# Attention software pipeline: loops aligned to head pairs on four engines, with the ScalarE probability copy and VectorE output accumulation reordered

A Trainium2 kernel in raw Bass, reviewed for correctness before it was run.

## The reference

~~~python
import numpy as np
import jax
import jax.numpy as jnp
def _softmax(x, axis=-1):
    return jax.nn.softmax(x, axis=axis)
def _gelu(x):
    return jax.nn.gelu(x, approximate=True)
def _silu(x):
    return jax.nn.silu(x)
def _sigmoid(x):
    return jax.nn.sigmoid(x)
def _layernorm(x, axis=-1, eps=1e-05):
    m = jnp.mean(x, axis=axis, keepdims=True)
    v = jnp.var(x, axis=axis, keepdims=True)
    return (x - m) / jnp.sqrt(v + eps)
def _scatter_add(tgt, idx, src, axis=0):
    return tgt.at[idx].add(src)
def _segment_sum(src, seg, n):
    return jax.ops.segment_sum(src, seg, n)
kernel_name = 'mk_decoder_postln_d1_seqx_r8_bb624a'
def setup_inputs(seed: int=0):
    np.random.seed(seed)
    _w = jnp.asarray
    def _rec_inputs():
        import jax
        import jax.numpy as jnp
        _rk = jax.random.key(seed)
        x = 0.000341 + 1 * jax.random.normal(jax.random.fold_in(_rk, 1), (8, 128, 256), jnp.float32)
        _lenS = 128 - jax.random.randint(jax.random.fold_in(_rk, 7), (8,), 0, max(1, 128 // 4) + 1, jnp.int32)
        _lenS2 = 128 - jax.random.randint(jax.random.fold_in(_rk, 8), (8,), 0, max(1, 128 // 4) + 1, jnp.int32)
        _ctx_2048P = jax.random.normal(jax.random.fold_in(_rk, 11), (8, 16, 256), jnp.float32)
        _ctx_2048c = jax.random.dirichlet(jax.random.fold_in(_rk, 511), 0.3 * jnp.ones((16,), jnp.float32), (8, 128))
        _ctx_2048t = jnp.einsum('bsk,bkd->bsd', _ctx_2048c, _ctx_2048P)
        _ctx_2048t = _ctx_2048t * jax.lax.rsqrt(jnp.mean(jnp.square(_ctx_2048t)) + 1e-12) * 0.953939
        ctx_2048 = -1.47943e-05 + 1.00017 * (_ctx_2048t + 0.3 * jax.random.normal(jax.random.fold_in(_rk, 611), (8, 128, 256), jnp.float32))
        return (x, ctx_2048)
    x, ctx_2048 = _rec_inputs()
    def _L0_attn_setup():
        import jax, jax.numpy as jnp
        import numpy as np
        import math
        B, L, D = (2, 256, 256)
        H, DH = (16, 128)
        R = 16
        WIN = 64
        EPS = 1e-06
        def _lora_proj(h, Wb, A, Bm, scale):
            return h @ Wb.T + h @ A.T @ Bm.T * scale
        def _rope_freqs(seq_len, d_head):
            half = d_head // 2
            theta = 1.0 / 10000.0 ** (jnp.arange(half, dtype=jnp.float32) / half)
            freqs = jnp.arange(seq_len, dtype=jnp.float32)[:, None] * theta[None, :]
            emb = jnp.concatenate([freqs, freqs], axis=-1)
            return (jnp.cos(emb), jnp.sin(emb))
        def _apply_rope(x, cos, sin):
            half = x.shape[-1] // 2
            x1, x2 = (x[..., :half], x[..., half:])
            rotated = jnp.concatenate([-x2, x1], axis=-1)
            return x * cos[None, None] + rotated * sin[None, None]
        key = jax.random.key(seed)
        ks = jax.random.split(key, 16)
        def rn(k, shape, s=1.0):
            return jax.random.normal(k, shape, dtype=jnp.float32) * s
        d_in_std = 1.0 / math.sqrt(D)
        return {'x': rn(ks[0], (B, L, D)), 'norm_w': jnp.ones((D,), jnp.float32), 'wq': rn(ks[1], (H * DH, D), d_in_std), 'wk': rn(ks[2], (H * DH, D), d_in_std), 'wv': rn(ks[3], (H * DH, D), d_in_std), 'wo': rn(ks[4], (D, H * DH), d_in_std), 'qA': rn(ks[5], (R, D), 0.02), 'qB': rn(ks[6], (H * DH, R), 0.02), 'kA': rn(ks[7], (R, D), 0.02), 'kB': rn(ks[8], (H * DH, R), 0.02), 'vA': rn(ks[9], (R, D), 0.02), 'vB': rn(ks[10], (H * DH, R), 0.02), 'oA': rn(ks[11], (R, H * DH), 0.02), 'oB': rn(ks[12], (D, R), 0.02)}
    _L0_attn_all = _L0_attn_setup()
    _L0_attn_in = {k: v for k, v in _L0_attn_all.items() if k in ('norm_w', 'wq', 'wk', 'wv', 'wo', 'qA', 'qB', 'kA', 'kB', 'vA', 'vB', 'oA', 'oB')}
    del _L0_attn_all
    def _L0_xattn_setup():
        import jax, jax.numpy as jnp
        import numpy as np
        def _wkv(time_decay, time_first, k, v):
            w = -jnp.exp(time_decay)
            u = time_first
            B, T, C = k.shape
            aa = jnp.zeros((B, C), dtype=k.dtype)
            bb = jnp.zeros((B, C), dtype=k.dtype)
            pp = jnp.full((B, C), -1e+38, dtype=k.dtype)
            def step(carry, kv_t):
                aa, bb, pp = carry
                kt, vt = kv_t
                ww = u + kt
                q = jnp.maximum(pp, ww)
                e1 = jnp.exp(pp - q)
                e2 = jnp.exp(ww - q)
                y_t = (e1 * aa + e2 * vt) / (e1 * bb + e2)
                ww2 = pp + w
                q2 = jnp.maximum(ww2, kt)
                e1b = jnp.exp(ww2 - q2)
                e2b = jnp.exp(kt - q2)
                new_carry = (e1b * aa + e2b * vt, e1b * bb + e2b, q2)
                return (new_carry, y_t)
            ks = jnp.transpose(k, (1, 0, 2))
            vs = jnp.transpose(v, (1, 0, 2))
            _, ys = jax.lax.scan(step, (aa, bb, pp), (ks, vs))
            return jnp.transpose(ys, (1, 0, 2))
        key = jax.random.key(seed)
        k1, k2, k3, k4 = jax.random.split(key, 4)
        B, T, C = (8, 128, 256)
        return {'batch_size': B, 'seq_len': T, 'embedding_dim': C, 'time_decay': jax.random.normal(k1, (C,), dtype=jnp.float32), 'time_first': jax.random.normal(k2, (C,), dtype=jnp.float32), 'k': jax.random.normal(k3, (B, T, C), dtype=jnp.float32), 'v': jax.random.normal(k4, (B, T, C), dtype=jnp.float32)}
    _L0_xattn_all = _L0_xattn_setup()
    _L0_xattn_in = {k: v for k, v in _L0_xattn_all.items() if k in ('time_decay', 'time_first')}
    del _L0_xattn_all
    def _L0_ffn_setup():
        import jax, jax.numpy as jnp
        import numpy as np
        HIDDEN = 256
        INTER = 1024
        COMPRESSION = 128.9
        def _n_ctrl(out_size, in_size):
            return max(16, int(out_size * in_size / COMPRESSION))
        def _catmull_rom_grid(n_ctrl, n_samples):
            t = np.linspace(0.0, n_ctrl - 1.0, n_samples, dtype=np.float64)
            i = np.clip(np.floor(t).astype(np.int64), 0, n_ctrl - 2)
            f = (t - i).astype(np.float32)
            idx = np.stack([np.clip(i + k, 0, n_ctrl - 1) for k in (-1, 0, 1, 2)], axis=0)
            return (jnp.asarray(idx.astype(np.int32)), jnp.asarray(f))
        def spline_reconstruct(control_points, out_size, in_size):
            n = out_size * in_size
            idx, f = _catmull_rom_grid(control_points.shape[0], n)
            p0, p1, p2, p3 = (control_points[idx[0]], control_points[idx[1]], control_points[idx[2]], control_points[idx[3]])
            f2 = f * f
            f3 = f2 * f
            w = 0.5 * (2.0 * p1 + (p2 - p0) * f + (2.0 * p0 - 5.0 * p1 + 4.0 * p2 - p3) * f2 + (3.0 * p1 - p0 - 3.0 * p2 + p3) * f3)
            return w.reshape(out_size, in_size)
        key = jax.random.key(seed)
        k0, k1, k2, k3 = jax.random.split(key, 4)
        hidden_states = jax.random.normal(k0, (4, 256, HIDDEN), dtype=jnp.float32)
        gate_cp = jax.random.normal(k1, (_n_ctrl(INTER, HIDDEN),), dtype=jnp.float32) * 0.02
        up_cp = jax.random.normal(k2, (_n_ctrl(INTER, HIDDEN),), dtype=jnp.float32) * 0.02
        down_cp = jax.random.normal(k3, (_n_ctrl(HIDDEN, INTER),), dtype=jnp.float32) * 0.02
        return {'hidden_states': hidden_states, 'gate_cp': gate_cp, 'up_cp': up_cp, 'down_cp': down_cp}
    _L0_ffn_all = _L0_ffn_setup()
    _L0_ffn_in = {k: v for k, v in _L0_ffn_all.items() if k in ('gate_cp', 'up_cp', 'down_cp')}
    del _L0_ffn_all
    return {'x': x, 'ctx_2048': ctx_2048, 'L0_attn_norm_w': _L0_attn_in['norm_w'], 'L0_attn_wq': _L0_attn_in['wq'], 'L0_attn_wk': _L0_attn_in['wk'], 'L0_attn_wv': _L0_attn_in['wv'], 'L0_attn_wo': _L0_attn_in['wo'], 'L0_attn_qA': _L0_attn_in['qA'], 'L0_attn_qB': _L0_attn_in['qB'], 'L0_attn_kA': _L0_attn_in['kA'], 'L0_attn_kB': _L0_attn_in['kB'], 'L0_attn_vA': _L0_attn_in['vA'], 'L0_attn_vB': _L0_attn_in['vB'], 'L0_attn_oA': _L0_attn_in['oA'], 'L0_attn_oB': _L0_attn_in['oB'], 'L0_xattn_time_decay': _L0_xattn_in['time_decay'], 'L0_xattn_time_first': _L0_xattn_in['time_first'], 'L0_ffn_gate_cp': _L0_ffn_in['gate_cp'], 'L0_ffn_up_cp': _L0_ffn_in['up_cp'], 'L0_ffn_down_cp': _L0_ffn_in['down_cp']}
def reference(x, ctx_2048, L0_attn_norm_w, L0_attn_wq, L0_attn_wk, L0_attn_wv, L0_attn_wo, L0_attn_qA, L0_attn_qB, L0_attn_kA, L0_attn_kB, L0_attn_vA, L0_attn_vB, L0_attn_oA, L0_attn_oB, L0_xattn_time_decay, L0_xattn_time_first, L0_ffn_gate_cp, L0_ffn_up_cp, L0_ffn_down_cp):
    import jax
    import jax.numpy as jnp
    def _L0_attn_ref(x, norm_w, wq, wk, wv, wo, qA, qB, kA, kB, vA, vB, oA, oB):
        import jax, jax.numpy as jnp
        import numpy as np
        import math
        B, L, D = (2, 256, 256)
        H, DH = (16, 128)
        R = 16
        WIN = 64
        EPS = 1e-06
        def _lora_proj(h, Wb, A, Bm, scale):
            return h @ Wb.T + h @ A.T @ Bm.T * scale
        def _rope_freqs(seq_len, d_head):
            half = d_head // 2
            theta = 1.0 / 10000.0 ** (jnp.arange(half, dtype=jnp.float32) / half)
            freqs = jnp.arange(seq_len, dtype=jnp.float32)[:, None] * theta[None, :]
            emb = jnp.concatenate([freqs, freqs], axis=-1)
            return (jnp.cos(emb), jnp.sin(emb))
        def _apply_rope(x, cos, sin):
            half = x.shape[-1] // 2
            x1, x2 = (x[..., :half], x[..., half:])
            rotated = jnp.concatenate([-x2, x1], axis=-1)
            return x * cos[None, None] + rotated * sin[None, None]
        lora_scale = 1.0 / qA.shape[0]
        residual = x
        h = x * jax.lax.rsqrt(jnp.mean(x * x, axis=-1, keepdims=True) + EPS) * norm_w
        Q = _lora_proj(h, wq, qA, qB, lora_scale)
        K = _lora_proj(h, wk, kA, kB, lora_scale)
        V = _lora_proj(h, wv, vA, vB, lora_scale)
        b, l, _ = x.shape
        Q = Q.reshape(b, l, H, DH).transpose(0, 2, 1, 3)
        K = K.reshape(b, l, H, DH).transpose(0, 2, 1, 3)
        V = V.reshape(b, l, H, DH).transpose(0, 2, 1, 3)
        cos, sin = _rope_freqs(l, DH)
        Q = _apply_rope(Q, cos, sin)
        K = _apply_rope(K, cos, sin)
        i = jnp.arange(l)[:, None]
        j = jnp.arange(l)[None, :]
        valid = (j <= i) & (j >= i - WIN + 1)
        mask = jnp.where(valid, 0.0, -jnp.inf).astype(x.dtype)
        scores = jnp.einsum('bhqd,bhkd->bhqk', Q, K) / math.sqrt(DH)
        attn = jax.nn.softmax(scores + mask[None, None], axis=-1)
        out = jnp.einsum('bhqk,bhkd->bhqd', attn, V)
        out = out.transpose(0, 2, 1, 3).reshape(b, l, H * DH)
        out = _lora_proj(out, wo, oA, oB, lora_scale)
        return residual + out
    def _L0_xattn_ref(batch_size, seq_len, embedding_dim, time_decay, time_first, k, v):
        import jax, jax.numpy as jnp
        import numpy as np
        def _wkv(time_decay, time_first, k, v):
            w = -jnp.exp(time_decay)
            u = time_first
            B, T, C = k.shape
            aa = jnp.zeros((B, C), dtype=k.dtype)
            bb = jnp.zeros((B, C), dtype=k.dtype)
            pp = jnp.full((B, C), -1e+38, dtype=k.dtype)
            def step(carry, kv_t):
                aa, bb, pp = carry
                kt, vt = kv_t
                ww = u + kt
                q = jnp.maximum(pp, ww)
                e1 = jnp.exp(pp - q)
                e2 = jnp.exp(ww - q)
                y_t = (e1 * aa + e2 * vt) / (e1 * bb + e2)
                ww2 = pp + w
                q2 = jnp.maximum(ww2, kt)
                e1b = jnp.exp(ww2 - q2)
                e2b = jnp.exp(kt - q2)
                new_carry = (e1b * aa + e2b * vt, e1b * bb + e2b, q2)
                return (new_carry, y_t)
            ks = jnp.transpose(k, (1, 0, 2))
            vs = jnp.transpose(v, (1, 0, 2))
            _, ys = jax.lax.scan(step, (aa, bb, pp), (ks, vs))
            return jnp.transpose(ys, (1, 0, 2))
        assert seq_len <= 128
        return _wkv(time_decay, time_first, k, v)
    def _L0_ffn_ref(hidden_states, gate_cp, up_cp, down_cp):
        import jax, jax.numpy as jnp
        import numpy as np
        HIDDEN = 256
        INTER = 1024
        COMPRESSION = 128.9
        def _n_ctrl(out_size, in_size):
            return max(16, int(out_size * in_size / COMPRESSION))
        def _catmull_rom_grid(n_ctrl, n_samples):
            t = np.linspace(0.0, n_ctrl - 1.0, n_samples, dtype=np.float64)
            i = np.clip(np.floor(t).astype(np.int64), 0, n_ctrl - 2)
            f = (t - i).astype(np.float32)
            idx = np.stack([np.clip(i + k, 0, n_ctrl - 1) for k in (-1, 0, 1, 2)], axis=0)
            return (jnp.asarray(idx.astype(np.int32)), jnp.asarray(f))
        def spline_reconstruct(control_points, out_size, in_size):
            n = out_size * in_size
            idx, f = _catmull_rom_grid(control_points.shape[0], n)
            p0, p1, p2, p3 = (control_points[idx[0]], control_points[idx[1]], control_points[idx[2]], control_points[idx[3]])
            f2 = f * f
            f3 = f2 * f
            w = 0.5 * (2.0 * p1 + (p2 - p0) * f + (2.0 * p0 - 5.0 * p1 + 4.0 * p2 - p3) * f2 + (3.0 * p1 - p0 - 3.0 * p2 + p3) * f3)
            return w.reshape(out_size, in_size)
        gate_w = spline_reconstruct(gate_cp, INTER, HIDDEN)
        up_w = spline_reconstruct(up_cp, INTER, HIDDEN)
        down_w = spline_reconstruct(down_cp, HIDDEN, INTER)
        gate = jnp.einsum('bsh,ih->bsi', hidden_states, gate_w)
        up = jnp.einsum('bsh,ih->bsi', hidden_states, up_w)
        inter = jax.nn.silu(gate) * up
        return jnp.einsum('bsi,hi->bsh', inter, down_w)
    x = _layernorm(x + _L0_attn_ref(x, L0_attn_norm_w, L0_attn_wq, L0_attn_wk, L0_attn_wv, L0_attn_wo, L0_attn_qA, L0_attn_qB, L0_attn_kA, L0_attn_kB, L0_attn_vA, L0_attn_vB, L0_attn_oA, L0_attn_oB), axis=-1)
    x = _layernorm(x + _L0_xattn_ref(8, 128, 256, L0_xattn_time_decay, L0_xattn_time_first, x, ctx_2048), axis=-1)
    x = _layernorm(x + _L0_ffn_ref(x, L0_ffn_gate_cp, L0_ffn_up_cp, L0_ffn_down_cp), axis=-1)
    return x
_drawn_inputs = setup_inputs
def setup_inputs(seed=0):
    import zlib
    import numpy as np
    out = dict(_drawn_inputs(seed))
    spreads = {'L0_attn_norm_w': (1.0, 0.2)}
    factors = {'L0_attn_qA': 8.0,
     'L0_attn_qB': 8.0,
     'L0_attn_kA': 8.0,
     'L0_attn_kB': 8.0,
     'L0_attn_vA': 8.0,
     'L0_attn_vB': 8.0,
     'L0_attn_oA': 8.0,
     'L0_attn_oB': 8.0,
     'L0_ffn_up_cp': 2.955,
     'L0_ffn_down_cp': 3.13}
    for name, (base, spread) in spreads.items():
        noise = np.random.default_rng([zlib.crc32(name.encode()), seed]).standard_normal(out[name].shape)
        drawn = base * np.exp(spread * noise) if base else spread * noise
        out[name] = jnp.asarray(drawn.astype(out[name].dtype))
    for name, factor in factors.items():
        out[name] = (out[name] * factor).astype(out[name].dtype)
    return out
~~~

## The kernel before

This version passed the check below.

Parts that the change does not touch are left out, as marked.

~~~python
from contextlib import ExitStack
import concourse.bass as bass
from concourse import mybir
F32 = mybir.dt.float32
F32R = mybir.dt.float32r
BF16 = mybir.dt.bfloat16
I32 = mybir.dt.int32
ALU = mybir.AluOpType
ACT = mybir.ActivationFunctionType
AX = mybir.AxisListType
P = 128
B, T, D = 8, 128, 256
H, DH = 16, 128
RANK = 16
WINDOW = 64
INTER = 1024
PAIRS = H // 2
GROUPS = 2
GB = B // GROUPS
GT = GB * T
DC = D // P
UNITS = PAIRS * GROUPS * 2
IB = INTER // P
CHUNK = 256
COLUMNS = D * INTER // P
RMS_EPS = 1e-6
LN_EPS = 1e-5
LORA_SCALE = 1.0 / RANK
NO_STATE = -1e38
FORGET = -2e38
MASKED = -3e38
RING = 4
# ... lines 33 to 36 left out
PAIR_BLOCKS = 19
FIRST_BLOCKS = 5
BLK_Q = [BLK_Q0, BLK_Q1, BLK_Q2, BLK_Q3]
BLK_K = [BLK_K0, BLK_K1, BLK_K2, BLK_K3]
MID = {BLK_Q0: 0, BLK_K0: 1, BLK_Q1: 2, BLK_K1: 3, BLK_Q2: 4, BLK_K2: 5, BLK_GEN: 6, BLK_GEN + 1: 7,
       BLK_GEN + 2: 8, BLK_Q3: 9, BLK_K3: 10}
PAIR_MIDS = 11
WKV_DVE, WKV_POOL, WKV_ACT = 10, 6, 4
FIRST_MIDS = 4
def block_at(p, k):
    if isinstance(p, int) and p == PAIRS - 1 and k > BLK_LQK0:
        k -= 1
    return FIRST_BLOCKS + PAIR_BLOCKS * p + k
def mid_at(p, k):
    return FIRST_MIDS + PAIR_MIDS * p + MID[k]
def bank_user_before(p, k):
    if k >= RING:
        return block_at(p, k - RING)
    if isinstance(p, int) and p == 0:
        return [0, 1, 4, 3][k]
    return block_at(p, {0: 16, 1: 17, 2: 18, 3: 15}[k]) - PAIR_BLOCKS
def wait_for(engine, sem, count):
    if isinstance(count, int) and count <= 0:
        return
    engine.wait_ge(sem, count)
def decoder_layer(nc, x, ctx_t, small, consts, lora_a, lora_b, w_qkv, w_o, knots, spline, piece, out):
    with ExitStack() as stack:
        def sb(name, shape, dt=F32):
            return stack.enter_context(nc.sbuf_tensor(name, shape, dt))
        def ps(name):
            return stack.enter_context(nc.psum_tensor(name, [P, 512], F32))
        def sem(name):
            return stack.enter_context(nc.semaphore(name))
# ... lines 70 to 96 left out
        prob = [sb(f"prob{n}", [P, GB, T]) for n in range(2)]
        pt = sb("pt", [P, GB, T])
        ot_hi = sb("ot_hi", [P, GB, T], F32R)
        ot_lo = sb("ot_lo", [P, GB, T], F32R)
# ... lines 101 to 135 left out
        s_bank = ps("s_bank")
        to_bank = ps("to_bank")
        wo_bank = [ps(f"wo_bank{n}") for n in range(2)]
        got_x, got_small, got_cst, got_la = sem("got_x"), sem("got_small"), sem("got_cst"), sem("got_la")
# ... lines 140 to 154 left out
        inv_ready, prob_ready = sem("inv_ready"), sem("prob_ready")
        pt_full, pt_ready = sem("pt_full"), sem("pt_ready")
        ot_full, ot_hi_ready, ot_ready = sem("ot_full"), sem("ot_hi_ready"), sem("ot_ready")
        wo_full, acc_added = sem("wo_full"), sem("acc_added")
        stats_step, stats_ready, ln_step, ln_inv_ready, ln_ready = (
# ... lines 160 to 180 left out
        def _(sp):
# ... lines 182 to 215 left out
            load_lora_b(1)
            with sp.Fori(0, PAIRS - 1) as i:
                sp.wait_ge(blk_free, block_at(i, BLK_LV) + 1)
                load_w(i + 1)
# ... lines 220 to 233 left out
        def _(pe):
# ... lines 235 to 301 left out
            def turn_probs(u, par):
                wait_for(pe, prob_ready, u + 1)
                wait_for(pe, ot_ready, u)
                for b in range(GB):
                    mm = pe.transpose(to_bank[:, T * b:T * b + T], prob[par][:, b, :], ident)
                mm.then_inc(pt_full, 1)
            def probs_v(u, p, c):
                g, hh = c // 2, c % 2
                wait_for(pe, pt_ready, u + 1)
                wait_for(pe, blk_free, block_at(p, (BLK_V0, BLK_V1)[g] + 1) + 1)
                for b in range(GB):
                    mm = pe.matmul(to_bank[:, T * b:T * b + T], v_now[g][:, b, DH * hh:DH * hh + DH], pt[:, b, :],
                                   start=True, stop=True)
                mm.then_inc(ot_full, 1)
            def out_project(u, p, c):
                g, hh = c // 2, c % 2
# ... lines 318 to 321 left out
                for b in range(GB):
                    o = (ot_hi[:, b, :], ot_lo[:, b, :])
                    mm = product(wo_bank[b // 2][:, 256 * (b % 2):256 * (b % 2) + 256], o,
                                 [wo[part][:, hh, :] for part in range(2)], hh == 0 and b % 2 == 0, hh == 1)
                mm.then_inc(wo_full, 1)
            def slot(s, p, c):
                static = isinstance(s, int)
                active = not static or s < UNITS
                if c == 3 and (not static or p + 1 < PAIRS):
                    lora_qk(p, 0, BLK_LQK0)
                if c == 0 and active:
                    lora_qk(p, 1, BLK_LQK1)
                if active:
                    project(p, c, 0)
                if not static or 0 <= s - 1 < UNITS:
                    scores(s - 1, (c + 1) % 2)
                if active:
                    project(p, c, 1)
                if not static or 0 <= s - 2 < UNITS:
                    turn_probs(s - 2, c % 2)
                if not static or 0 <= s - 3 < UNITS:
                    out_project(s - 3, p - (c < 3), (c + 1) % 4)
                if active:
                    if c == 0:
                        lora_v(p)
# ... lines 347 to 351 left out
                    if c == 3:
                        values(p, 1)
                if not static or 0 <= s - 2 < UNITS:
                    probs_v(s - 2, p - (c < 2), (c + 2) % 4)
            pe.wait_ge(got_cst, 16)
            for n in range(4):
                dc, g = n // 2, n % 2
                for j in range(GB):
                    b = GB * g + j
                    wait_for(pe, x_normed, b + 1)
                    mm = pe.transpose(ring[n][:, T * j:T * j + T], acc[:, b, P * dc:P * dc + P], ident)
                mm.then_inc(blk_full, 1)
            pe.wait_ge(la_ready, 1)
            pe.wait_ge(lb_ready, 1)
            pe.wait_ge(blk_free, 3)
            for m in range(2):
                for dc in range(DC):
                    n = 2 * m + dc
                    mm = pe.matmul(ring[2][:, P * n:P * n + P], la[:, m, P * dc:P * dc + P], lb[:, 0:P],
                                   start=True, stop=True)
            mm.then_inc(blk_full, 1)
            pe.wait_ge(blk_free, 4)
            pe.wait_ge(small_cast, 2)
            pe.wait_ge(phi_cast, 1)
            for s in range(3):
                slot(s, 0, s)
            with pe.Fori(0, PAIRS - 1) as i:
                for j in range(4):
                    slot(4 * i + 3 + j, i + (j > 0), (3 + j) % 4)
            for s in range(UNITS - 1, UNITS + 3):
                slot(s, s // 4, s % 4)
            def x1_to_channels(g):
                wait_for(pe, ln_ready, GB * (g + 1))
                wait_for(pe, blk_free, block_at(PAIRS - 1, 18) + 1)
                for c in range(DC):
                    for j in range(GB):
                        mm = pe.transpose(ring[2 * g + c][:, T * j:T * j + T],
                                          x_raw[:, GB * g + j, P * c:P * c + P], ident)
                    mm.then_inc(x1t_full, 1)
            def y_to_tokens(g):
                wait_for(pe, wkv_dve, WKV_DVE * DC * (g + 1))
                if g == 0:
                    wait_for(pe, exp_ready, UNITS)
                    wait_for(pe, ot_ready, UNITS)
                else:
                    wait_for(pe, x2t_ready, DC * g)
                for j, bank in enumerate((s_bank, to_bank)):
                    for n in range(2):
                        b = 2 * j + n
                        for c in range(DC):
                            mm = pe.transpose(bank[:, 256 * n + P * c:256 * n + P * c + P], y_t[c][:, b, :], ident)
                    mm.then_inc(y_full, 1)
            def x2_to_features(g):
                wait_for(pe, ln_ready, GB * (2 + g + 1))
                for c, bank in enumerate((s_bank, to_bank)):
                    for j in range(GB):
                        mm = pe.transpose(bank[:, T * j:T * j + T], x_raw[:, GB * g + j, P * c:P * c + P], ident)
                    mm.then_inc(x2t_full, 1)
            def down(g, ib):
# ... lines 411 to 414 left out
                for b in range(GB):
                    a = [part[:, b, :] for part in inner_parts[n % 2]]
                    mm = product(wo_bank[b // 2][:, 256 * (b % 2):256 * (b % 2) + 256], a,
                                 [fw[2][part][:, 256 * ib:256 * ib + 256] for part in range(2)],
                                 ib == 0 and b % 2 == 0, ib == IB - 1)
                mm.then_inc(down_full, 1)
            def ffn(g):
# ... lines 422 to 447 left out
        def _(act):
            copy = nc.scalar.activation
            def halves(p, c, m):
                k = (BLK_Q, BLK_K)[m][c]
# ... lines 452 to 455 left out
                flat = turned[m][:, :, :].rearrange("p b t -> p (b t)")
                copy(flat[0:64, :], bank[64:128, :], ACT.Copy)
                copy(flat[64:128, :], bank[0:64, :], ACT.Copy).then_inc(blk_mid, 1)
            def high_weights(n_parity, dst, free):
                wait_for(act, blk_free, free)
                copy(dst, w_sum[:, n_parity, :], ACT.Copy).then_inc(w_hi_ready, 1)
            def lora_high(e):
                wait_for(act, got_lb, 48 * (e + 1))
                copy(lb[:, :], lb_raw[:, :], ACT.Copy).then_inc(lb_hi_ready, 1)
            def flat3(t):
                return t.rearrange("p a b -> p (a b)")
            def exponentials(u, par):
                wait_for(act, max_ready, u + 1)
                wait_for(act, pt_full, u - 1)
                wait_for(act, inv_ready, u)
                for b in range(GB):
                    ins = copy(prob[par][:, b, :], s_bank[:, T * b:T * b + T], ACT.Exp,
                               bias=neg_max[:, b:b + 1], scale=1.0, accum_out=row_sum[:, b:b + 1])
                ins.then_inc(exp_ready, 1)
            def first_piece(p, w):
                k = BLK_GEN + w
                wait_for(act, blk_full, block_at(p, k) + 1)
                wait_for(act, fw_ready, 3 * p + (w == 2))
                copy(made[:, w % 2, :], ring[k % RING][:, 0:CHUNK], ACT.Copy).then_inc(blk_mid, 1)
            def high_spline(p, w):
                wait_for(act, blk_free, block_at(p, BLK_GEN + w) + 1)
                dst, src = weight_views(w, p, 0)
                copy(dst, src, ACT.Copy).then_inc(fw_hi_ready, 1)
            def high_out(u):
                wait_for(act, ot_full, u + 1)
                wait_for(act, wo_full, u)
                copy(flat3(ot_hi[:, :, :]), to_bank[:, :], ACT.Copy).then_inc(ot_hi_ready, 1)
            def slot(s, p, c):
                static = isinstance(s, int)
                active = not static or s < UNITS
                if active:
                    halves(p, c, 0)
                if not static or 0 <= s - 1 < UNITS:
                    exponentials(s - 1, (c + 1) % 2)
                if active:
                    halves(p, c, 1)
                if c == 3 and (not static or p + 1 < PAIRS):
                    wait_for(act, blk_full, block_at(p, BLK_LQK0) + 1)
                    high_weights(0, flat3(wqk[0][0][:, :, :]), block_at(p, BLK_LQK0) + 1)
                if c == 0 and active:
                    wait_for(act, blk_full, block_at(p, BLK_LQK1) + 1)
                    high_weights(1, flat3(wqk[1][0][:, :, :]), block_at(p, BLK_LQK1) + 1)
                if not static or 0 <= s - 2 < UNITS:
                    wait_for(act, pt_full, s - 1)
                    wait_for(act, ot_full, s - 2)
                    copy(flat3(pt[:, :, :]), to_bank[:, :], ACT.Copy).then_inc(pt_ready, 1)
                if active and c == 0:
                    wait_for(act, blk_full, block_at(p, BLK_LV) + 1)
                    high_weights(0, flat3(wv[0][:, :, :]), block_at(p, BLK_LV) + 1)
                if active and c == 1:
                    wait_for(act, blk_full, block_at(p, BLK_LV) + 1)
                    lora_high(p + 1)
                    wait_for(act, coef_made, p + 1)
                    if not static or p > 0:
                        wait_for(act, blk_full, block_at(p, BLK_GEN + 2) + 1 - PAIR_BLOCKS)
                    copy(flat3(coef_hi[:, :, :]), flat3(coef[:, :, :]), ACT.Copy).then_inc(coef_hi_ready, 1)
                if active and c == 2:
                    wait_for(act, blk_full, block_at(p, BLK_LWO) + 1)
                    wait_for(act, wo_full, 4 * p)
                    high_weights(1, flat3(wo[0][:, :, :]), block_at(p, BLK_LWO) + 1)
                    first_piece(p, 0)
                    first_piece(p, 1)
                    high_spline(p, 0)
                    first_piece(p, 2)
                if not static or 0 <= s - 2 < UNITS:
                    high_out(s - 2)
                if active and c == 2:
                    high_spline(p, 1)
                    high_spline(p, 2)
            act.dma_start(sm[:, :, :], small).then_inc(got_small, 16)
            act.dma_start(cst[:, :, :], consts).then_inc(got_cst, 16)
            for b in range(B):
                wait_for(act, got_x, 32)
                if b:
                    act.wait_ge(squared, b)
                copy(squares[:, :], x_raw[:, b, :], ACT.Square, accum_out=sum_sq[:, b:b + 1]).then_inc(squared, 1)
            act.wait_ge(got_cst, 16)
            copy(phi[:, :, :], cst[:, 6:9, :], ACT.Copy).then_inc(phi_cast, 1)
            act.wait_ge(got_la, 48)
            copy(la[:, :, :], la_raw[:, :, :], ACT.Copy, scale=LORA_SCALE).then_inc(la_hi_ready, 1)
            lora_high(0)
            act.wait_ge(got_small, 16)
            for n in range(4):
                dc, g = n // 2, n % 2
                act.wait_ge(blk_full, n + 1)
                copy(xt_hi[:, dc, GT * g:GT * g + GT], ring[n][:, :], ACT.Copy, scale=sm[:, 0, dc:dc + 1]
                     ).then_inc(blk_mid, 1)
            copy(decay[:, :], sm[:, 1, :], ACT.Exp).then_inc(decay_exp, 1)
            act.wait_ge(blk_full, 5)
            high_weights(0, flat3(wqk[0][0][:, :, :]), 5)
            for s in range(3):
                slot(s, 0, s)
            with act.Fori(0, PAIRS - 1) as i:
                for j in range(4):
                    slot(4 * i + 3 + j, i + (j > 0), (3 + j) % 4)
            for s in range(UNITS - 1, UNITS + 3):
                slot(s, s // 4, s % 4)
            def wkv(g, c):
                n = DC * g + c
                wait_for(act, x1t_full, n + 1)
                wait_for(act, exts_set, 4)
                wait_for(act, wkv_dve, WKV_DVE * n)
                wait_for(act, wkv_pool, WKV_POOL * n)
                copy(k_ext[:, :, 1:], ring[n][:, :].rearrange("p (b t) -> p b t", b=GB), ACT.Copy).then_inc(k_copied, 1)
                for buf, engine_sem, count in ((e_old[:, :, :], wkv_pool, WKV_POOL * n + 1),
                                               (e_new[:, :, :], wkv_dve, WKV_DVE * n + 3),
                                               (add_k[:, :, 1:], wkv_pool, WKV_POOL * n + 2),
                                               (keep[:, :, 1:], wkv_dve, WKV_DVE * n + 4)):
                    wait_for(act, engine_sem, count)
                    copy(buf, buf, ACT.Exp).then_inc(wkv_act, 1)
            def x2_high(g):
                for c, bank in enumerate((s_bank, to_bank)):
                    wait_for(act, x2t_full, DC * g + c + 1)
                    copy(xt_hi[:, c, GT * g:GT * g + GT], bank[:, :], ACT.Copy).then_inc(x2t_hi, 1)
            def ffn(g):
                def high(n):
                    wait_for(act, up_used, n + 1)
                    wait_for(act, down_full, n - 1)
                    copy(flat3(inner_parts[n % 2][0][:, :, :]), flat3(gated[n % 2][:, :, :]), ACT.Copy, scale=0.5).then_inc(inter_hi, 1)
                for ib in range(IB):
                    n = IB * g + ib
                    wait_for(act, gate_full, n + 1)
                    wait_for(act, gate_used, n - 1)
                    copy(flat3(th[n % 2]), ring[2 * (n % 2)][:, :], ACT.Tanh, scale=0.5).then_inc(tanh_ready, 1)
                    if ib:
                        high(n - 1)
# ... lines 587 to 596 left out
        def _(dve):
            v = nc.vector
            def flat3(t):
                return t.rearrange("p a b -> p (a b)")
            def flat(t):
                return flat3(t[:, :, :])
            def low(dst, src, high):
                return v.tensor_tensor(dst, src, high.bitcast(F32), ALU.subtract)
# ... lines 605 to 618 left out
            def add_rotated(u, p, c, m, ready):
# ... lines 620 to 623 left out
                v.tensor_tensor(dst[:, :, :], straight[m][:, :, :], turned[m][:, :, :], ALU.add).then_inc(ready, 1)
            def add_to_acc(u, p, g):
                wait_for(dve, wo_full, u + 1)
                wait_for(dve, acc_added, 1 + 4 * p)
                for j in range(2):
                    part = acc[:, GB * g + 2 * j:GB * g + 2 * j + 2, :]
                    v.tensor_tensor(flat3(part), wo_bank[j][:, :], flat3(part), ALU.add).then_inc(acc_added, 1)
            def second_piece(p, w):
                k = BLK_GEN + w
                wait_for(dve, blk_mid, mid_at(p, k) + 1)
                wait_for(dve, got_second, 16 * (p + 1))
                dve.sem_inc(piece_due, 1)
                v.copy_predicated(made[:, w % 2, :], second[:, :], ring[k % RING][:, CHUNK:2 * CHUNK]
                                  ).then_inc(blk_free, 1)
            def low_spline(p, w):
                wait_for(dve, fw_hi_ready, 3 * p + w + 1)
                dst, src = weight_views(w, p, 1)
                low(dst, src, weight_views(w, p, 0)[0]).then_inc(fw_ready, 1)
            def slot(s, p, c):
                static = isinstance(s, int)
                active = not static or s < UNITS
                if c == 3 and (not static or p + 1 < PAIRS):
                    sum_weights(4 * p + 4, 0, BLK_LQK0, block_at(p, BLK_LQK0), w_raw[:, 0, :], got_w, 16 * (p + 2))
                if c == 0 and active:
                    sum_weights(4 * p + 1, 1, BLK_LQK1, block_at(p, BLK_LQK1), w_raw[:, 1, :], got_w, 16 * (p + 1))
                if not static or 0 <= s - 1 < UNITS:
                    wait_for(dve, scores_ready, s)
                    wait_for(dve, exp_ready, s - 1)
                    v.tensor_reduce(neg_max[:, :], s_bank[:, :].rearrange("p (b t) -> p b t", b=GB), AX.X, ALU.max,
                                    negate=True).then_inc(max_ready, 1)
                if active:
                    cosine(p, c, 0)
                if not static or 0 <= s - 1 < UNITS:
                    wait_for(dve, exp_ready, s)
                    wait_for(dve, prob_ready, s - 1)
                    v.reciprocal(row_inv[:, :], row_sum[:, :]).then_inc(inv_ready, 1)
                if active:
                    cosine(p, c, 1)
                if (not static or 0 <= s - 3 < UNITS) and (c + 1) % 2 == 1:
                    add_to_acc(s - 3, p - (c < 3), (c + 1) % 4 // 2)
                if active:
                    add_rotated(s, p, c, 0, q_ready)
                    if c == 0:
                        sum_weights(4 * p + 2, 0, BLK_LV, block_at(p, BLK_LV), w_raw[:, 2, :], got_w, 16 * (p + 1))
                    if c in (1, 3):
                        g = c // 2
                        for j in range(2):
                            k = (BLK_V0, BLK_V1)[g] + j
                            wait_for(dve, blk_full, block_at(p, k) + 1)
                            v.tensor_copy(flat3(v_now[g][:, 2 * j:2 * j + 2, :]), ring[k % RING][:, :]
                                          ).then_inc(blk_free, 1)
                    if c == 2:
                        sum_weights(4 * p + 3, 1, BLK_LWO, block_at(p, BLK_LWO), wo_raw[:, :], got_wo, 16 * (p + 1))
                    add_rotated(s, p, c, 1, k_ready)
                    if c == 1:
                        lora_low(p + 1)
                    if c == 2:
                        second_piece(p, 0)
                        second_piece(p, 1)
                        low_spline(p, 0)
                        second_piece(p, 2)
                if not static or 0 <= s - 2 < UNITS:
                    wait_for(dve, ot_hi_ready, s - 1)
                    low(flat(ot_lo), to_bank[:, :], flat(ot_hi)).then_inc(ot_ready, 1)
                if active and c == 2:
                    low_spline(p, 1)
                    low_spline(p, 2)
            dve.wait_ge(la_hi_ready, 1)
            v.scalar_tensor_tensor(la[64:96, :, :], la_raw[64:96, :, :], LORA_SCALE, la[64:96, :, :].bitcast(F32),
                                   ALU.mult, ALU.subtract).then_inc(la_ready, 1)
            lora_low(0)
            for b in range(B):
                wait_for(dve, rms_ready, 1)
                v.tensor_scalar(acc[:, b, :], x_raw[:, b, :], rms_inv[:, b:b + 1], None, ALU.mult).then_inc(x_normed, 1)
            dve.wait_ge(got_cst, 16)
            v.tensor_copy(ident_b[:, :], ident).then_inc(small_cast, 1)
            v.tensor_copy(mask_b[:, :], cst[:, 5, :]).then_inc(small_cast, 1)
            for n in range(4):
                dc, g = n // 2, n % 2
                cols = slice(GT * g, GT * g + GT)
                dve.wait_ge(blk_mid, n + 1)
                v.scalar_tensor_tensor(xt_lo[:, dc, cols], ring[n][:, :], sm[:, 0, dc:dc + 1],
                                       xt_hi[:, dc, cols].bitcast(F32), ALU.mult, ALU.subtract).then_inc(blk_free, 1)
            sum_weights(0, 0, 2, 4, w_raw[:, 0, :], got_w, 16)
            dve.wait_ge(blk_full, 4)
            v.tensor_scalar(acc[:, :, :], x_raw[:, :, :], 2.0, None, ALU.mult).then_inc(acc_added, 1)
            for s in range(3):
                slot(s, 0, s)
            with dve.Fori(0, PAIRS - 1) as i:
                for j in range(4):
                    slot(4 * i + 3 + j, i + (j > 0), (3 + j) % 4)
            for s in range(UNITS - 1, UNITS + 3):
                slot(s, s // 4, s % 4)
            def layer_norm(n, g, src):
                for j in range(GB):
                    b = GB * g + j
                    wait_for(dve, ln_ready, GB * n)
                    v.bn_stats(stats[:, j, :], src[:, b, :]).then_inc(stats_step, 1)
                for j in range(GB):
                    wait_for(dve, stats_step, GB * n + j + 1)
                    v.bn_aggr(mean_var[:, j, :], stats[:, j, :]).then_inc(stats_ready, 1)
                wait_for(dve, ln_inv_ready, n + 1)
                wait_for(dve, stats_ready, GB * n + GB)
                for j in range(GB):
                    b = GB * g + j
                    v.tensor_scalar(x_raw[:, b, :], src[:, b, :], mean_var[:, j, 0:1], ln_inv[:, j:j + 1],
                                    ALU.subtract, ALU.mult).then_inc(ln_ready, 1)
            def wkv(g, c):
                n = DC * g + c
                done = WKV_DVE * n
                decay_c, first_c = decay[:, c:c + 1], sm[:, 2, c:c + 1]
                k_now = k_ext[:, :, 1:]
                before, now = top[:, :, 0:T], top[:, :, 1:]
                wait_for(dve, k_copied, n + 1)
                wait_for(dve, wkv_dve, done)
# ... lines 739 to 761 left out
            def add_y(g):
                for j, bank in enumerate((s_bank, to_bank)):
                    part = flat3(x_raw[:, GB * g + 2 * j:GB * g + 2 * j + 2, :])
                    wait_for(dve, y_full, 2 * g + j + 1)
                    v.tensor_tensor(part, bank[:, :], part, ALU.add).then_inc(y_added, 1)
                dve.wait_ge(y_added, 2 * g + 2)
            def x2_low(g):
                for c, bank in enumerate((s_bank, to_bank)):
                    cols = slice(GT * g, GT * g + GT)
                    wait_for(dve, x2t_hi, DC * g + c + 1)
                    low(xt_lo[:, c, cols], bank[:, :], xt_hi[:, c, cols]).then_inc(x2t_ready, 1)
            def ffn(g):
# ... lines 774 to 778 left out
                for ib in range(IB):
                    n = IB * g + ib
                    wait_for(dve, tanh_ready, n + 1)
                    wait_for(dve, inter_ready, n - 1)
                    v.scalar_tensor_tensor(flat(gated[n % 2]), flat3(th[n % 2]), 1.0, ring[2 * (n % 2)][:, :],
                                           ALU.add, ALU.mult).then_inc(gate_used, 1)
                    if ib:
# ... lines 786 to 791 left out
            def add_down(g):
                wait_for(dve, down_full, IB * (g + 1))
                for j in range(2):
                    part = flat3(x_raw[:, GB * g + 2 * j:GB * g + 2 * j + 2, :])
                    v.tensor_tensor(part, wo_bank[j][:, :], part, ALU.add).then_inc(down_added, 1)
                dve.wait_ge(down_added, 2 * g + 2)
# ... lines 798 to 834 left out
        def _(pool):
            gp = nc.gpsimd
            def flat3(t):
                return t.rearrange("p a b -> p (a b)")
            def sine(p, c, m):
                s = 4 * p + c
                wait_for(pool, blk_mid, mid_at(p, (BLK_Q, BLK_K)[m][c]) + 1)
                gp.tensor_tensor(turned[m][:, :, :], turned[m][:, :, :],
                                 rope_sin[m].unsqueeze(1).to_broadcast([P, GB, T]), ALU.mult).then_inc(turned_ready, 1)
            def low_weights(n, parity, dst, high):
                wait_for(pool, w_hi_ready, n + 1)
                gp.tensor_tensor(dst, w_sum[:, parity, :], high.bitcast(F32), ALU.subtract).then_inc(w_ready, 1)
            def slot(s, p, c):
                static = isinstance(s, int)
                active = not static or s < UNITS
                if active and c == 1:
                    wait_for(pool, got_knots, 16 * (p + 1))
                    wait_for(pool, got_tab, 48 * (p + 1))
                    wait_for(pool, coef_ready, p)
                    gp.tensor_tensor(coef[:, :, :], spline_tab[:, :, :],
                                     knot_rows[:, :].unsqueeze(1).to_broadcast([96, 2, CHUNK]), ALU.mult
                                     ).then_inc(coef_made, 1)
                if active:
                    sine(p, c, 0)
                if not static or 0 <= s - 1 < UNITS:
                    par = (c + 1) % 2
                    wait_for(pool, inv_ready, s)
                    gp.tensor_tensor(prob[par][:, :, :], prob[par][:, :, :],
                                     row_inv[:, :].unsqueeze(2).to_broadcast([P, GB, T]), ALU.mult
                                     ).then_inc(prob_ready, 1)
                if active:
                    sine(p, c, 1)
                if c == 3 and (not static or p + 1 < PAIRS):
                    low_weights(4 * p + 4, 0, flat3(wqk[0][1][:, :, :]), flat3(wqk[0][0][:, :, :]))
                if active and c == 0:
                    low_weights(4 * p + 1, 1, flat3(wqk[1][1][:, :, :]), flat3(wqk[1][0][:, :, :]))
                    low_weights(4 * p + 2, 0, flat3(wv[1][:, :, :]), flat3(wv[0][:, :, :]))
                if active and c == 1:
                    wait_for(pool, coef_hi_ready, p + 1)
                    gp.tensor_tensor(flat3(coef_lo[:, :, :]), flat3(coef[:, :, :]),
                                     flat3(coef_hi[:, :, :]).bitcast(F32), ALU.subtract).then_inc(coef_ready, 1)
                if active and c == 2:
                    low_weights(4 * p + 3, 1, flat3(wo[1][:, :, :]), flat3(wo[0][:, :, :]))
            gp.memset(half[:, :], -0.5).then_inc(half_set, 1)
            pool.wait_ge(squared, B)
            gp.tensor_scalar(mean_sq[:, :], sum_sq[:, :], 1.0 / D, RMS_EPS, ALU.mult, ALU.add).then_inc(rms_step, 1)
            pool.wait_ge(rms_step, 1)
            pool.wait_ge(half_set, 1)
            gp.tensor_tensor(rms_inv[:, :], mean_sq[:, :], half[:, :], ALU.pow).then_inc(rms_ready, 1)
            low_weights(0, 0, flat3(wqk[0][1][:, :, :]), flat3(wqk[0][0][:, :, :]))
            pool.wait_ge(got_cst, 16)
            for s in range(3):
                slot(s, 0, s)
            with pool.Fori(0, PAIRS - 1) as i:
                for j in range(4):
                    slot(4 * i + 3 + j, i + (j > 0), (3 + j) % 4)
            for s in range(UNITS - 1, UNITS + 3):
                slot(s, s // 4, s % 4)
            def layer_norm(n):
                wait_for(pool, stats_ready, GB * (n + 1))
                gp.tensor_scalar(var_eps[:, :], mean_var[:, :, 1], LN_EPS, None, ALU.add).then_inc(ln_step, 1)
                wait_for(pool, ln_step, n + 1)
                wait_for(pool, ln_ready, GB * n)
                gp.tensor_tensor(ln_inv[:, :], var_eps[:, :], half[:, 0:GB], ALU.pow).then_inc(ln_inv_ready, 1)
            def wkv(g, c):
                n = DC * g + c
                v_now = v_t[:, c, GT * g:GT * g + GT].rearrange("p (b t) -> p b t", b=GB)
                before, now = top[:, :, 0:T], top[:, :, 1:]
                pool.wait_ge(wkv_dve, WKV_DVE * n + 2)
                gp.tensor_tensor(e_old[:, :, :], before, peak[:, :, :], ALU.subtract).then_inc(wkv_pool, 1)
                gp.tensor_tensor(add_k[:, :, 1:], k_ext[:, :, 1:], now, ALU.subtract).then_inc(wkv_pool, 1)
                pool.wait_ge(wkv_act, WKV_ACT * n + 3)
                gp.tensor_tensor(add_v[:, :, 1:], add_k[:, :, 1:], v_now, ALU.mult).then_inc(wkv_pool, 1)
                pool.wait_ge(wkv_dve, WKV_DVE * n + 5)
                gp.tensor_tensor(den[:, :, :], e_old[:, :, :], bb[:, :, 0:T], ALU.mult).then_inc(wkv_pool, 1)
                gp.tensor_tensor(peak[:, :, :], e_new[:, :, :], v_now, ALU.mult).then_inc(wkv_pool, 1)
                pool.wait_ge(wkv_dve, WKV_DVE * n + 6)
                gp.tensor_tensor(num[:, :, :], e_old[:, :, :], aa[:, :, 0:T], ALU.mult).then_inc(wkv_pool, 1)
            pool.wait_ge(got_v, 16)
            layer_norm(0)
            layer_norm(1)
# ... lines 916 to 923 left out
def spline_tables():
    import numpy as np
    knots_n = max(16, int(INTER * D / 128.9))
    t = np.linspace(0.0, knots_n - 1.0, D * INTER, dtype=np.float64)
# ... lines 928 to 955 left out
def constant_tables(phi):
    import numpy as np
    half = DH // 2
    theta = (1.0 / 10000.0 ** (np.arange(half) / half)).astype(np.float32)
# ... lines 960 to 971 left out
def lay_out(inputs):
    import numpy as np
    a = {k.replace("L0_", "").replace("attn_", ""): np.asarray(v) for k, v in inputs.items()}
    f = np.float32
# ... lines 976 to 1012 left out
def kernel(**inputs):
    import numpy as _np
    import concourse.bacc as _bacc
    from concourse import mybir as _mybir
    from concourse.bass_utils import run_bass_kernel_spmd as _run
    nc = _bacc.Bacc("TRN2", target_bir_lowering=False, num_devices=1)
    arrays, args = {}, []
    for name, a in lay_out(inputs).items():
        a = _np.ascontiguousarray(a)
        arrays[f"in_{name}_dram"] = a
        args.append(nc.dram_tensor(f"in_{name}_dram", a.shape, _mybir.dt.from_np(a.dtype), kind="ExternalInput").ap())
    args.append(nc.dram_tensor("out_0_dram", (B, T, D), F32, kind="ExternalOutput").ap())
# ... lines 1025 to 1028 left out
~~~

## The change

The unrolled pipeline now runs pair 0 and pair 7 statically and loops over whole pairs 1 to 6. Each trip is therefore four slots of one pair, instead of straddling two pairs. ScalarE evacuates the transposed probabilities before it splits the next LoRA-merged weights, so TensorE gets `pt` sooner. VectorE adds a finished output projection to `acc` one slot later, near the start of the slot, when `wo_full` should already have been reached, so it waits less.

~~~diff
--- before.py
+++ after.py
@@ -372,14 +372,14 @@
             mm.then_inc(blk_full, 1)
             pe.wait_ge(blk_free, 4)
             pe.wait_ge(small_cast, 2)
             pe.wait_ge(phi_cast, 1)
-            for s in range(3):
+            for s in range(4):
                 slot(s, 0, s)
-            with pe.Fori(0, PAIRS - 1) as i:
-                for j in range(4):
-                    slot(4 * i + 3 + j, i + (j > 0), (3 + j) % 4)
-            for s in range(UNITS - 1, UNITS + 3):
+            with pe.Fori(1, PAIRS - 1) as pair:
+                for c in range(4):
+                    slot(4 * pair + c, pair, c)
+            for s in range(UNITS - 4, UNITS + 3):
                 slot(s, s // 4, s % 4)
             def x1_to_channels(g):
                 wait_for(pe, ln_ready, GB * (g + 1))
                 wait_for(pe, blk_free, block_at(PAIRS - 1, 18) + 1)
@@ -493,18 +493,18 @@
                 if not static or 0 <= s - 1 < UNITS:
                     exponentials(s - 1, (c + 1) % 2)
                 if active:
                     halves(p, c, 1)
+                if not static or 0 <= s - 2 < UNITS:
+                    wait_for(act, pt_full, s - 1)
+                    wait_for(act, ot_full, s - 2)
+                    copy(flat3(pt[:, :, :]), to_bank[:, :], ACT.Copy).then_inc(pt_ready, 1)
                 if c == 3 and (not static or p + 1 < PAIRS):
                     wait_for(act, blk_full, block_at(p, BLK_LQK0) + 1)
                     high_weights(0, flat3(wqk[0][0][:, :, :]), block_at(p, BLK_LQK0) + 1)
                 if c == 0 and active:
                     wait_for(act, blk_full, block_at(p, BLK_LQK1) + 1)
                     high_weights(1, flat3(wqk[1][0][:, :, :]), block_at(p, BLK_LQK1) + 1)
-                if not static or 0 <= s - 2 < UNITS:
-                    wait_for(act, pt_full, s - 1)
-                    wait_for(act, ot_full, s - 2)
-                    copy(flat3(pt[:, :, :]), to_bank[:, :], ACT.Copy).then_inc(pt_ready, 1)
                 if active and c == 0:
                     wait_for(act, blk_full, block_at(p, BLK_LV) + 1)
                     high_weights(0, flat3(wv[0][:, :, :]), block_at(p, BLK_LV) + 1)
                 if active and c == 1:
@@ -547,14 +547,14 @@
                      ).then_inc(blk_mid, 1)
             copy(decay[:, :], sm[:, 1, :], ACT.Exp).then_inc(decay_exp, 1)
             act.wait_ge(blk_full, 5)
             high_weights(0, flat3(wqk[0][0][:, :, :]), 5)
-            for s in range(3):
+            for s in range(4):
                 slot(s, 0, s)
-            with act.Fori(0, PAIRS - 1) as i:
-                for j in range(4):
-                    slot(4 * i + 3 + j, i + (j > 0), (3 + j) % 4)
-            for s in range(UNITS - 1, UNITS + 3):
+            with act.Fori(1, PAIRS - 1) as pair:
+                for c in range(4):
+                    slot(4 * pair + c, pair, c)
+            for s in range(UNITS - 4, UNITS + 3):
                 slot(s, s // 4, s % 4)
             def wkv(g, c):
                 n = DC * g + c
                 wait_for(act, x1t_full, n + 1)
@@ -645,8 +645,10 @@
                 if c == 3 and (not static or p + 1 < PAIRS):
                     sum_weights(4 * p + 4, 0, BLK_LQK0, block_at(p, BLK_LQK0), w_raw[:, 0, :], got_w, 16 * (p + 2))
                 if c == 0 and active:
                     sum_weights(4 * p + 1, 1, BLK_LQK1, block_at(p, BLK_LQK1), w_raw[:, 1, :], got_w, 16 * (p + 1))
+                if active and c % 2 == 1 and (not static or s >= 4):
+                    add_to_acc(s - 4, p - 1, c // 2)
                 if not static or 0 <= s - 1 < UNITS:
                     wait_for(dve, scores_ready, s)
                     wait_for(dve, exp_ready, s - 1)
                     v.tensor_reduce(neg_max[:, :], s_bank[:, :].rearrange("p (b t) -> p b t", b=GB), AX.X, ALU.max,
@@ -658,10 +660,10 @@
                     wait_for(dve, prob_ready, s - 1)
                     v.reciprocal(row_inv[:, :], row_sum[:, :]).then_inc(inv_ready, 1)
                 if active:
                     cosine(p, c, 1)
-                if (not static or 0 <= s - 3 < UNITS) and (c + 1) % 2 == 1:
-                    add_to_acc(s - 3, p - (c < 3), (c + 1) % 4 // 2)
+                if static and s >= UNITS and c % 2 == 0:
+                    add_to_acc(s - 3, p - 1, (c + 1) % 4 // 2)
                 if active:
                     add_rotated(s, p, c, 0, q_ready)
                     if c == 0:
                         sum_weights(4 * p + 2, 0, BLK_LV, block_at(p, BLK_LV), w_raw[:, 2, :], got_w, 16 * (p + 1))
@@ -706,14 +708,14 @@
                                        xt_hi[:, dc, cols].bitcast(F32), ALU.mult, ALU.subtract).then_inc(blk_free, 1)
             sum_weights(0, 0, 2, 4, w_raw[:, 0, :], got_w, 16)
             dve.wait_ge(blk_full, 4)
             v.tensor_scalar(acc[:, :, :], x_raw[:, :, :], 2.0, None, ALU.mult).then_inc(acc_added, 1)
-            for s in range(3):
+            for s in range(4):
                 slot(s, 0, s)
-            with dve.Fori(0, PAIRS - 1) as i:
-                for j in range(4):
-                    slot(4 * i + 3 + j, i + (j > 0), (3 + j) % 4)
-            for s in range(UNITS - 1, UNITS + 3):
+            with dve.Fori(1, PAIRS - 1) as pair:
+                for c in range(4):
+                    slot(4 * pair + c, pair, c)
+            for s in range(UNITS - 4, UNITS + 3):
                 slot(s, s // 4, s % 4)
             def layer_norm(n, g, src):
                 for j in range(GB):
                     b = GB * g + j
@@ -882,14 +884,14 @@
             pool.wait_ge(half_set, 1)
             gp.tensor_tensor(rms_inv[:, :], mean_sq[:, :], half[:, :], ALU.pow).then_inc(rms_ready, 1)
             low_weights(0, 0, flat3(wqk[0][1][:, :, :]), flat3(wqk[0][0][:, :, :]))
             pool.wait_ge(got_cst, 16)
-            for s in range(3):
+            for s in range(4):
                 slot(s, 0, s)
-            with pool.Fori(0, PAIRS - 1) as i:
-                for j in range(4):
-                    slot(4 * i + 3 + j, i + (j > 0), (3 + j) % 4)
-            for s in range(UNITS - 1, UNITS + 3):
+            with pool.Fori(1, PAIRS - 1) as pair:
+                for c in range(4):
+                    slot(4 * pair + c, pair, c)
+            for s in range(UNITS - 4, UNITS + 3):
                 slot(s, s // 4, s % 4)
             def layer_norm(n):
                 wait_for(pool, stats_ready, GB * (n + 1))
                 gp.tensor_scalar(var_eps[:, :], mean_var[:, :, 1], LN_EPS, None, ALU.add).then_inc(ln_step, 1)
~~~

## The check

The check is the build for the chip, then a run in the instruction-level simulator with its race detector on. The run must end, and the outputs must be finite and agree with the reference within bounds. The ways it can end:

A. it passes
B. a data race: two accesses to the same memory (SBUF, PSUM or DRAM) that nothing orders, a PSUM bank conflict among them
C. a semaphore race: a wait that different increments can meet, or an increment or clear that is not ordered with a wait and can change what the wait sees
D. deadlock or hang: instructions wait on each other for ever, whether the build finds the cycle, the simulator stops, or the run times out
E. NaN or inf turns up in an output or on the way
F. wrong values: finite, but they differ from the reference by more than the check allows
G. a read of memory that was never written or still holds another tile's data, or an access out of bounds
H. the build refuses the kernel: no space, an operand or instruction that the hardware rules do not allow, or a check of the builder such as low-precision accumulation
I. the chip stops the program with an error

## The review, before the run

**Slot coverage.** The prologue runs s = 0..3, the loop runs pairs 1..6 (s = 4..27), and the tail runs s = 28..34. Each slot occurs once on each of the four engines. SP keeps its own loop of seven loads.

**`acc_added` / `wo_bank`.**
- Active odd slots from s = 5 to 31 add units 1, 3, ..., 27. The tail adds unit 29 at s = 32 and unit 31 at s = 34, so there are 16 calls and 32 increments, as before.
- The pair arguments (`p - 1`) and groups (`c // 2`, `(c + 1) % 4 // 2`) match.
- TensorE's `out_project(s - 3)` with hh = 0 falls in odd slots and needs the add of unit s-4. That add now stands near the start of VectorE's slot s, behind at most the `sum_weights` for LQK0, and itself needs only `wo_full` from TensorE's slot s-1; TensorE issues LQK0 before `out_project` in slot s, so there is no cycle.
- At s = 33, `out_project(30)` follows the add of unit 29 in slot 32.

**ScalarE order.**
- Only c = 3 and c = 0 change.
- The `pt` copy waits for `turn_probs(s - 2)`, which TensorE issues after `project(p, c, 1)`.
- That could deadlock only if K0 needed the LQK1 weights. `halves(p, c, 1)` already preceded that split in the passing version, so `wqk[1]` serves the odd heads, first used at c = 1.
- The `blk_full` waits still protect `wqk` from being overwritten early.
- `to_bank` keeps its chain `pt_full`, `pt_ready`, `ot_full`, `ot_hi_ready`, `ot_ready`.

**Static versus dynamic pair index.** This is the place to trust least. `block_at` shifts indices only for an integer p: `if isinstance(p, int) and p == PAIRS - 1 and k > BLK_LQK0: k -= 1`. Before, slots 28..30 used the loop expression `i + 1`, so only slot 31 (c = 3) saw an integer 7. Now slot 28 (p = 7, c = 0) is static.

`bank_user_before` then evaluates `block_at(p, {0: 16, 1: 17, 2: 18, 3: 15}[k]) - PAIR_BLOCKS`. It names a block of pair 6 by calling `block_at` with p = 7. Slot c = 3 issues LQK0, Q3, K3 and two V1 blocks as the last five of 19, so `BLK_LQK0` is 14 and all four values are above it. Each gets pair 7's missing-LQK0 shift, although pair 6 does have that block:

- k = 0 (LQK1, `ring[0]`): 5 + 133 + 15 - 19 = 134. The last user is K3 of pair 6, block 135.
- k = 1 (Q0, `ring[1]`): 135 instead of 136, the first V1 block.
- k = 2: 136 instead of 137. k = 3: 133 instead of 134.

The ring wait itself is in omitted lines. By the `+ 1` convention used elsewhere, TensorE would start LQK1 at `blk_free` >= 135, when only Q3 is released. VectorE's `cosine(6, 3, 1)` may still be reading K3 from `ring[0]`.

Nothing else visible closes that gap:
- TensorE's latest wait on a semaphore other than `blk_free` is `pt_ready` in `probs_v(25)`. It orders ScalarE's K3 copies, since `halves` comes first, but not VectorE's cosine.
- The V1 blocks reuse banks 1 and 2, so they wait for blocks 13 and 14 of that pair.
- `acc_added` comes from near the start of VectorE's slot 27, before that cosine.

Q0 has the same gap. At `blk_free` >= 136, K3 is released, but the V1 `tensor_copy` from `ring[1]` comes only after `add_rotated`. The weights for Q0 depend on LQK0, not on V1. K0 and LV are covered because `scores(27)` first needs the rotated K, which follows both V1 copies in VectorE order.

This is a TensorE write against an unordered VectorE read of the same PSUM bank. The Trainium skill's PSUM page says such an overlap is a bank collision that the hardware does not arbitrate.

**Other static p = 7 uses.** `BLK_GEN + 2` is below 14, `mid_at` has no special case, and `probs_v` and `out_project` pass 6 where they should. Shapes, dtypes and numerics are unchanged. The short wait cannot hang, because it is met early.

Chances: A 8%, B 83%, C 2%, D 3%, E 0.5%, F 2.5%, G 0.5%, H 0.3%, I 0.2%.

Forecast: B.

## The result

The version failed with a data race.

~~~text
PsumBankConflict: PSUM bank conflict (core 0): PE WRITE(ring0) and the earlier DVE READ(ring0) both use PSUM bank 0, partitions 0-31, and nothing orders them: the earlier instruction is DVE instruction #334 and engine PE is only synchronized with DVE instructions through #332. Two engines may not access one 2048-byte PSUM bank within the same 32-partition quadrant at the same time, reads included and whether or not their bytes overlap (here partitions 0-127 on DVE and 0-127 on PE): the bank is one single-ported RAM per partition and the hardware does not arbitrate. On trn2 the NEFF runs to completion and NRT reports TRAINIUM_NC_ERROR_TYPE_PSUM_COLLISION (NRT_EXEC_COMPLETED_WITH_ERR, code 1004), a colliding read can return corrupted data and a colliding Activation or DVE write is mostly dropped; measured for every pairing of a PE write, an Activation read or write and a DVE read or write in one block, clean across quadrants and across banks. Order the two with a semaphore wait, or put them on different banks. (neuron-cc's scheduler fences such pairs, in a pass concourse does not run; Tile serializes the accesses to each PSUM bank.)
Prior Instruction I-2603 : DVE TensorTensor wait:S[k_ready]>=R[DVE_tmp_2580] out=[dt.float32@straight1_set:[[512, 128], [1, 512]]] in=[dt.float32@ring0_set:[[512, 128], [1, 512]], dt.float32@cst_set+256:[[1152, 128], [0, 4], [1, 128]]] op=AluOpType.mult  update:S[blk_free]++1
Current Instruction I-745 :  PE Matmult wait:S[blk_free]>=135 out=[dt.float32@ring0_set:[[512, 128], [1, 128]]] in=[dt.float32r@lb_set+128:[[768, 96], [1, 128]], dt.float32r@la_set:[[1024, 96], [1, 128]]] start_tensor_calc=True stop_tensor_calc=True tile_size=(128, 128) tile_position=(0, 0) 
~~~

## The repair

A later version passed the same check. Against the failing version:

~~~diff
--- before.py
+++ after.py
@@ -48,19 +48,19 @@
         k -= 1
     return FIRST_BLOCKS + PAIR_BLOCKS * p + k
 def mid_at(p, k):
     return FIRST_MIDS + PAIR_MIDS * p + MID[k]
 def bank_user_before(p, k):
     if k >= RING:
         return block_at(p, k - RING)
     if isinstance(p, int) and p == 0:
         return [0, 1, 4, 3][k]
-    return block_at(p, {0: 16, 1: 17, 2: 18, 3: 15}[k]) - PAIR_BLOCKS
+    return block_at(p - 1, {0: 16, 1: 17, 2: 18, 3: 15}[k])
 def wait_for(engine, sem, count):
     if isinstance(count, int) and count <= 0:
         return
     engine.wait_ge(sem, count)
 def decoder_layer(nc, x, ctx_t, small, consts, lora_a, lora_b, w_qkv, w_o, knots, spline, piece, out):
     with ExitStack() as stack:
         def sb(name, shape, dt=F32):
             return stack.enter_context(nc.sbuf_tensor(name, shape, dt))
         def ps(name):
~~~

## Why

The fault is a wait one count short. It comes from the static pair index reaching an old line of `bank_user_before`:

`return block_at(p, {0: 16, 1: 17, 2: 18, 3: 15}[k]) - PAIR_BLOCKS`

The line is meant to name the last user of a ring bank in the previous pair. It does so by calling `block_at` with the current pair and subtracting 19. `block_at` has a special case: `if isinstance(p, int) and p == PAIRS - 1 and k > BLK_LQK0: k -= 1`. Pair 7 issues no LQK0 block, so its later blocks move down by one. Pair 6 does issue one, so its blocks must not move.

Before the change, slots 28 to 30 were the last three of loop trip i = 6, where p was the expression `i + (j > 0)` and not an int. Of the slots that fill ring blocks, only slot 31 (c = 3) had an integer p of 7, and its blocks have k of at least `RING`, so they take the first branch. The change starts the tail at `UNITS - 4`, which is slot 28, and p = 7 is now an int at c = 0. The faulty line was already present and gave right values for the loop pairs, and the change made it run with the integer 7.

For LQK1 of pair 7 (k = 0, `ring[0]`), 16 becomes 15: 5 + 133 + 15 - 19 = 134, and the wait is 135. The last user of `ring[0]` is block 5 + 114 + 16 = 135, K3 of pair 6, so the wait should be 136. The tool prints `wait:S[blk_free]>=135` on the PE Matmult that writes `ring0_set`. The earlier access is the DVE TensorTensor that reads `ring0_set`, writes `straight1_set` and carries `update:S[blk_free]++1`. That fits `cosine(p, c, 1)` in the slot of unit 27.

The increment that this read makes is the 136th, which PE does not wait for. The numbers agree: PE is synchronized through #332, and the read is #334. In VectorE's slot the Q cosine, `v.reciprocal` and the K cosine stand in that order, which matches #332 to #334 if each cosine is one instruction. The lines of `cosine` are left out, so this last match is a reading.

The repair changes one line: `return block_at(p - 1, {0: 16, 1: 17, 2: 18, 3: 15}[k])`. For p = 7 it evaluates `block_at` at 6, which has no shift, and gives 135, so the wait is 136. For loop pairs the value is unchanged, because without the shift subtracting a pair and subtracting `PAIR_BLOCKS` are the same. This is a cure: PE now waits for the read itself to finish, and the later version passed. The repair also raises the waits for k = 1, 2 and 3 by one.

The loop regrouping, the moved `pt` copy and the moved `add_to_acc` remain in the passing version, so neither reordering was at fault.

The run reports only the first conflict. It does not show whether Q0 of pair 7 against the first V1 copy in `ring[1]` would have been reported too, though the arithmetic leaves that wait short as well. Nor does it show whether any output value would have been wrong.

## On a chip

Yes, whenever the two accesses overlap in time: the Trainium skill's PSUM page says that the bank is not arbitrated, that the run ends with status 1004, and that a colliding read mostly returns wrong data, which here would spoil K3 of pair 6. How often TensorE and VectorE would really meet there on a chip is not shown.

## The review in hindsight

The forecast and the cause were right. The deciding step was to ask which slots changed from a loop expression to an integer pair, and then to evaluate `bank_user_before` at 7 for each k: "k = 0 (LQK1, `ring[0]`): 5 + 133 + 15 - 19 = 134. The last user is K3 of pair 6, block 135." The run printed exactly the resulting wait, 135, and the same pair of accesses.

The second useful step was to look for another ordering that could have hidden the short wait. The review found that `probs_v(25)` orders ScalarE's copies and not VectorE's cosine, so the low count was not harmless. Its further claim about Q0 follows from the same arithmetic but is not confirmed, since the run stopped at the first conflict. No flaw that matters shows in the review. Its remark that only slot 31 saw an integer 7 before passes over `probs_v`, which gets an integer 7 in slots 32 and 33, but there the shift is right because the blocks are pair 7's own.

## What to carry to other kernels

When iterations move between a dynamic loop and static code, re-evaluate every helper that tests `isinstance(p, int)` or compares the index with its last value, for each iteration that changed sides. A helper that names something in the previous iteration should be called with the previous index, because subtracting a stride from the current one carries along the current one's special cases. A `wait_ge` count that is one too low does not by itself hang, so compare each wait with the number of the exact increment that releases the buffer.
